# A change to a kernel

A Trainium2 kernel in raw Bass. Each change is traced through the code before it is run; then its result is given, and at the end why.

## The inputs

From the reference program:

~~~python
kernel_name = 'mk_vit_tower_cls_d1_tok_img768_r4_5011b3'
~~~

The reference program's inputs, by name, type and shape:

~~~text
x: float32 [32, 1, 96, 96]
cls_tok: float32 [1, 1, 192]
L0_tok_W: float32 [192, 256]
L0_attn_ln1_w: float32 [192]
L0_attn_ln1_b: float32 [192]
L0_attn_ln2_w: float32 [192]
L0_attn_ln2_b: float32 [192]
L0_attn_decay: float32 [192]
L0_attn_first: float32 [192]
L0_attn_Wk_a: float32 [192, 192]
L0_attn_Wv_a: float32 [192, 192]
L0_attn_Wr_a: float32 [192, 192]
L0_attn_Wo_a: float32 [192, 192]
L0_attn_Wk_f: float32 [768, 192]
L0_attn_Wv_f: float32 [192, 768]
L0_attn_Wr_f: float32 [192, 192]
L0_ffn_router_w: float32 [16, 192]
L0_ffn_router_b: float32 [16]
L0_ffn_corr_bias: float32 [16]
L0_ffn_gWg: float32 [16, 192, 96]
L0_ffn_gbg: float32 [16, 96]
L0_ffn_gWu: float32 [16, 192, 96]
L0_ffn_gbu: float32 [16, 96]
L0_ffn_gWd: float32 [16, 96, 192]
L0_ffn_gbd: float32 [16, 192]
L0_ffn_sWg: float32 [192, 192]
L0_ffn_sbg: float32 [192]
L0_ffn_sWu: float32 [192, 192]
L0_ffn_sbu: float32 [192]
L0_ffn_sWd: float32 [192, 192]
L0_ffn_sbd: float32 [192]
~~~

## The kernel

This version passes the check below. Parts that the changes do not touch are left out, as marked.

~~~python
from contextlib import ExitStack
import concourse.bass as bass
from concourse import mybir
F32, F32R, I32 = mybir.dt.float32, mybir.dt.float32r, mybir.dt.int32
ALU, ACT = mybir.AluOpType, mybir.ActivationFunctionType
AXX = mybir.AxisListType.X
BATCH, SIDE, PATCH, C = 32, 6, 16, 192
T = SIDE * SIDE + 1
PIX = PATCH * PATCH
GROUPS = 4
IMGS = BATCH // GROUPS
N = IMGS * T
TILES = 3
TP = -(-N // TILES // 2) * 2
TS = [0, (N - TP) // 4 * 2, N - TP]
HID = 4 * C
UPS = HID // 128
EXPERTS, INNER, EGROUPS, TOPG, TOPK = 16, 96, 4, 2, 4
EPG = EXPERTS // EGROUPS
ECH = EXPERTS * INNER // 128
SCH = 2
SCALE = 2.5
EPS = 1e-5
NEG = -1e38
CROWS = 65
CLS = 33
RSQRT_SEED = float(0x5F3759DF)
NB = N // 2
WK = N + NB
BLOCKS = (slice(0, N), slice(N, WK))
def _pieces():
    yield ("cls", CLS, 1, C, False)
    yield ("mask", CLS, 1, N, False)
    yield from ((m, 128, 2, 128 + 3 * 64, True) for m in ("k", "v", "r"))
    yield ("rf", 128, 2, C, True)
    yield from ((f"up{i}", 128, 2, HID // 2, True) for i in range(2))
    yield ("router", 128, 2, EXPERTS, True)
    yield ("sgu", 128, 2, 2 * C, True)
    yield ("bd", CROWS, 1, C, False)
    yield from ((f"sel{i}", CROWS, ECH // 2, 128, False) for i in range(2))
    yield from ((f"egu{i}", 128, 2, 512, True) for i in range(ECH // 2))
WHOLE = [("tok", 128, 2), ("o", 128, 2), ("down", 128, UPS), ("sd", INNER, SCH), ("ed", 128, ECH)]
PIECES = list(_pieces())
PIECE_AT = {p[0]: n for n, p in enumerate(PIECES)}
RING, RING_COLS = 4, 2 * 512
def build(nc, A):
    ctx = ExitStack()
    with ctx:
        def sb(name, shape, dt=F32):
            return ctx.enter_context(nc.sbuf_tensor(name, shape, dt))
        def pb(name, shape):
            return ctx.enter_context(nc.psum_tensor(name, shape, F32))
        def sem(name):
            return ctx.enter_context(nc.semaphore(name))
        per_group, raised_before = {}, {}
        def counted(name, n, before_first=0):
            s = sem(name)
            per_group[s] = n
            raised_before[s] = before_first
            return s
        def at(s, g, n):
            return g * per_group[s] + (raised_before[s] + n)
        hi = {p[0]: sb(f"hi_{p[0]}", [p[1], p[2], p[3]], F32R) for p in PIECES}
        lo = {p[0]: sb(f"lo_{p[0]}", [p[1], p[2], p[3]], F32R) for p in PIECES if p[4]}
        whole = {name: sb(f"w_{name}", [p, n, C]) for name, p, n in WHOLE}
        raw = [sb(f"raw{i}", [128, RING_COLS]) for i in range(RING)]
        ident = sb("ident", [128, 128], F32R)
        ones_e = sb("ones_e", [TP, EXPERTS])
        columns = sb("columns", [128, sum(n for _, n in COLUMNS)])
        column, k = {}, 0
        for name, n in COLUMNS:
# ... lines 72 to 79 left out
        before = router_rows[:, 2 * EXPERTS:].rearrange("p (i j) -> p i j", j=EGROUPS)
# ... lines 81 to 91 left out
        stack_e = sb("stack_e", [128, 3, N], F32R)
        small = [None, *(dict((n, sb(n + i, shape, dt)) for n, shape, dt in (
            ("stats", [TP, TILES, 6], F32), ("mv", [TP, TILES, 2], F32), ("var", [TP, 2, TILES], F32),
            ("rstd", [TP, 2, TILES], F32), ("ny", [TP, 2, TILES], F32), ("seed", [TP, 2, TILES], I32),
            ("shift", [TP, 2, TILES], F32))) for i in "123")]
        K, KF, V, R = (sb(n, [128, WK]) for n in ("K", "KF", "V", "R"))
        M = [sb("Mf", [128, WK + 1]), sb("Mb", [128, WK + 1])]
        E1 = [sb("E1f", [128, WK]), sb("E1b", [128, WK])]
        SB = [sb("SBf", [128, WK + 1]), sb("SBb", [128, WK + 1])]
        SA = [sb("SAf", [128, WK + 1]), sb("SAb", [128, WK + 1])]
        top, own = sb("top", [128, WK]), sb("own", [128, WK])
        Z = sb("Z", [128, 2, N])
        AFTER = (slice(1, WK + 1), slice(0, WK))
        BEFORE = (slice(0, WK), slice(1, WK + 1))
        act, hid = sb("act", [128, 2, N]), sb("hid", [128, 2, N])
        relu, mix_hid = sb("relu", [128, N]), sb("mix_hid", [128, 2, N])
        sc, sfc, tmp_e, sel_e, eqs = (sb(n, [TP, TILES, EXPERTS]) for n in ("sc", "sfc", "tmp_e", "sel_e", "eqs"))
        pa, pb2, pc, pd = (sb(n, [TP, TILES, EGROUPS]) for n in ("pa", "pb2", "pc", "pd"))
        cmp1, cmp2 = (sb(n, [TP, TILES, EGROUPS, EGROUPS]) for n in ("cmp1", "cmp2"))
        top8 = sb("top8", [TP, TILES, 8])
        cnt = sb("cnt", [TP, TILES])
        ones48 = sb("ones48", [TP, TILES, CROWS])
        c48 = sb("c48", [TP, TILES, CROWS], F32R)
        cT = sb("cT", [CROWS, N], F32R)
        PF = pb("PF", [128, 2, 512])
        PQ = pb("PQ", [128, 512])
        PG = pb("PG", [128, 3, 512])
        PA = pb("PA", [128, 2, 512])
# ... lines 120 to 122 left out
        consts_done = sem("consts_done")
        setup_v = sem("setup_v")
        whole_in = {name: sem(f"in_{name}") for name, _, _ in WHOLE}
        rstd_ready, act_norm, norm_ready, pe_transposed, act_high, act_full, stack_ready = (
            [None, *(counted(f"{n}{i}", k) for i in (1, 2, 3))] for n, k in (
                ("rstd_ready", 1), ("act_norm", TILES), ("norm_ready", 1), ("pe_transposed", 2),
                ("act_high", 2), ("act_full", 2), ("stack_ready", 2)))
        pat_in = counted("pat_in", 16)
        pe_tok = counted("pe_tok", 1)
# ... lines 132 to 165 left out
        block = ctx.enter_context(nc.Block())
        BANKS = ((0, 0, 2), (1, 2, 3))
        def rows(P, bank, a, b):
            return P[0:TP, bank, 0:(b - a) * C].rearrange("p (t c) -> p t c", c=C)
        def tile_out(P, t):
            return P[0:TP, t // 2, (t % 2) * C:(t % 2 + 1) * C]
        def since(engine, s, g):
            if not (isinstance(g, int) and g == 0):
                engine.wait_ge(s, at(s, g, 0))
        @block.sync
        def _(sp):
            def piece(n):
                name, prt, slots, cols, _ = PIECES[n]
                if n >= RING:
                    sp.wait_ge(lo_done, n - RING + 1)
                sp.dma_start(raw[n % RING][0:prt, 0:slots * cols],
                             A[f"w_{name}"]).then_inc(raw_in[n % RING], 16)
            def unsplit(name):
                sp.dma_start(whole[name][:, :, :], A[f"w_{name}"]).then_inc(whole_in[name], 16)
            def patches(g):
                sp.dma_start(pat[:, :, :], A["patches"][bass.ds(g, 1)].rearrange("a p k n -> (a p) k n")).then_inc(pat_in, 16)
            def store(g):
                sp.wait_ge(out_ready, at(out_ready, g, 2))
                for t in range(TILES):
                    skip = TS[t - 1] + TP - TS[t] if t else 0
                    sp.dma_start(A["out"][bass.ds(g, 1), TS[t] + skip:TS[t] + TP, :].rearrange("a p c -> (a p) c"),
                                 rows_out[skip:TP, t, :]).then_inc(out_stored, 16)
            patches(0)
            unsplit("tok")
            for n in range(4):
                piece(n)
            unsplit("o")
            for n in range(4, 8):
                piece(n)
            unsplit("down")
            sp.wait_ge(pe_tok, at(pe_tok, 0, 1))
            patches(1)
            for n in range(8, 10):
                piece(n)
            unsplit("sd")
            for n in range(10, 13):
                piece(n)
            unsplit("ed")
            for n in range(13, len(PIECES)):
                piece(n)
            with sp.Fori(2, GROUPS) as g:
                sp.wait_ge(pe_tok, at(pe_tok, g - 1, 1))
                patches(g)
            with sp.Fori(0, GROUPS) as g:
                store(g)
            sp.wait_ge(out_stored, at(out_stored, GROUPS, 0))
        @block.gpsimd
        def _(pool):
            for n, (name, prt, slots, cols, has_lo) in enumerate(PIECES):
                src = raw[n % RING][0:prt, 0:slots * cols].rearrange("p (s c) -> p s c", s=slots)
                pool.wait_ge(hi_done, n + 1)
                if n:
                    pool.wait_ge(lo_done, n)
                if name in ("bd", "cls"):
                    low = slice(32, 64) if name == "bd" else slice(32, CLS)
                    nc.gpsimd.tensor_tensor(hi[name][low, :, :], src[low], hi[name][low, :, :].bitcast(F32),
                                            ALU.subtract).then_inc(lo_done, 1)
                elif not has_lo:
                    nc.gpsimd.memset(nothing[:, n:n + 1], 0.0).then_inc(lo_done, 1)
                else:
                    nc.gpsimd.tensor_tensor(lo[name][:, :, :], src, hi[name][:, :, :].bitcast(F32),
                                            ALU.subtract).then_inc(lo_done, 1)
        def advance(tracks, order):
            for track, upto in order:
                if track not in tracks:
                    continue
                if isinstance(upto, int):
                    for _ in range(upto):
                        next(tracks[track], None)
                else:
                    for name in tracks[track]:
                        if name == upto:
                            break
            for rest in tracks.values():
                for _ in rest:
                    pass
        def pipeline(engine, tracks, order):
            advance({name: tracks[name](engine, 0) for name in ("F", "W") if name in tracks}, order)
            advance({"F": tracks["F"](engine, 1), "M": tracks["M"](engine, 0)}, order)
            with engine.Fori(0, GROUPS - 2) as g:
                advance({"Y": tracks["Y"](engine, g), "M": tracks["M"](engine, g + 1), "F": tracks["F"](engine, g + 2)}, order)
            advance({"Y": tracks["Y"](engine, GROUPS - 2), "M": tracks["M"](engine, GROUPS - 1, False)}, order)
            advance({"Y": tracks["Y"](engine, GROUPS - 1)}, order)
        def act_high_parts(act_e):
            for n, (name, prt, slots, cols, _) in enumerate(PIECES):
                act_e.wait_ge(raw_in[n % RING], 16 * (n // RING + 1))
                nc.scalar.activation(hi[name][:, :, :], raw[n % RING][0:prt, 0:slots * cols].rearrange("p (s c) -> p s c", s=slots),
                                     ACT.Copy).then_inc(hi_done, 1)
                yield
        def act_norm_rows(act_e, g, n, x, col=0):
            for t in range(TILES):
                nc.scalar.activation(norm[n][:, t, 0:C], x[:, t, :], ACT.Identity, bias=small[n]["shift"][:, col, t:t + 1],
                                     scale=small[n]["rstd"][:, col, t:t + 1]).then_inc(act_norm[n], 1)
            act_e.wait_ge(act_norm[n], at(act_norm[n], g, TILES))
            nc.scalar.activation(norm[n][:, :, C:256], norm[n][:, :, 128:C], ACT.Copy).then_inc(norm_ready[n], 1)
        def act_stack(act_e, g, n, affine):
            for k in range(2):
                act_e.wait_ge(pe_transposed[n], at(pe_transposed[n], g, k + 1))
                for dst, done in ((stack[n], act_high[n]), (full[n], act_full[n])):
                    if affine:
                        nc.scalar.activation(dst[:, k, :], PF[:, k, 0:N], ACT.Identity, bias=ln_b[:, n - 1, k:k + 1],
                                             scale=ln_w[:, n - 1, k:k + 1]).then_inc(done, 1)
                    else:
                        nc.scalar.activation(dst[:, k, :], PF[:, k, 0:N], ACT.Copy).then_inc(done, 1)
# ... lines 275 to 310 left out
        def act_mid(act_e, g, beside=True):
# ... lines 312 to 364 left out
        def _(act_e):
            act_e.dma_start(columns[:, :], A["columns"]).then_inc(consts_in, 16)
            act_e.dma_start(router_rows[:, :], A["router_rows"].broadcast_to([TP, 2 * EXPERTS + EGROUPS * EGROUPS])).then_inc(consts_in, 16)
            high = act_high_parts(act_e)
            def weights(act_e, g):
                yield from high
            pipeline(act_e, {"F": act_front, "M": act_mid, "Y": act_experts, "W": weights}, ACT_ORDER)
        V_ = nc.vector
        def stepper(v, g, sem, spare):
            count, spares = [0], [0]
            def step(ins):
                count[0] += 1
                ins.then_inc(sem, 1)
            def settle():
                v.wait_ge(sem, at(sem, g, count[0]))
            def do(ins):
                step(ins)
                settle()
            def settle_apart():
                settle()
                V_.memset(spare[:, spares[0]:spares[0] + 1], 0.0)
                spares[0] += 1
            return step, settle, do, settle_apart, count
        def moments(steps, n, x):
            step, settle, do, settle_apart, _ = steps
            stats, mv, var = (small[n][k] for k in ("stats", "mv", "var"))
            for t in range(TILES):
                step(V_.bn_stats(stats[:, t, :], x[:, t, :]))
            settle_apart()
            for t in range(TILES):
                step(V_.bn_aggr(mv[:, t, :], stats[:, t, :]))
            yield
            settle()
            step(V_.tensor_scalar(var[:, 0, :], mv[:, :, 1], EPS, None, ALU.add))
            yield
            settle()
        def rsqrt(steps, n, cols):
            step, settle, do, _, _ = steps
            var, rstd, ny, seed = (small[n][k][:, 0:cols, :] for k in ("var", "rstd", "ny", "seed"))
            step(V_.tensor_scalar(seed, var.bitcast(I32), 1, None, ALU.logical_shift_right))
            yield
            settle()
            step(V_.tensor_scalar(rstd.bitcast(I32), seed, -1.0, RSQRT_SEED, ALU.mult, ALU.add))
            yield
            settle()
            for _ in range(3):
                step(V_.tensor_tensor(ny, rstd, rstd, ALU.mult))
                yield
                settle()
                step(V_.scalar_tensor_tensor(ny, ny, -0.5, var, ALU.mult, ALU.mult))
                yield
                settle()
                step(V_.scalar_tensor_tensor(rstd, ny, 1.5, rstd, ALU.add, ALU.mult))
                yield
                settle()
        def shift_rows(n):
            V_.scalar_tensor_tensor(small[n]["shift"][:, 0, :], small[n]["mv"][:, :, 0], -1.0, small[n]["rstd"][:, 0, :],
                                    ALU.mult, ALU.mult).then_inc(rstd_ready[n], 1)
        def split_low(v, g, n):
            v.wait_ge(act_high[n], at(act_high[n], g, 2))
            v.wait_ge(act_full[n], at(act_full[n], g, 2))
            V_.tensor_tensor(stack[n][:, 2, :], full[n][:, 0, :], stack[n][:, 0, :].bitcast(F32), ALU.subtract).then_inc(stack_ready[n], 1)
            up = slice(64, 128)
            V_.tensor_tensor(stack[n][up, 1, :], full[n][up, 1, :], stack[n][up, 1, :].bitcast(F32), ALU.subtract).then_inc(stack_ready[n], 1)
        def dve_front(v, g):
            steps = stepper(v, g, front_step, spare_v[:, 0:4])
            step, settle, do, settle_apart, count = steps
            mv, var, rstd, shift = (small[1][k] for k in ("mv", "var", "rstd", "shift"))
            v.wait_ge(tok_out, at(tok_out, g, 2))
            yield from moments(steps, 1, h0)
            step(V_.reciprocal(var[:, 1, :], var[:, 0, :]))
            yield
            settle()
            step(V_.tensor_tensor(var[:, 1, :], var[:, 1, :], mv[:, :, 1], ALU.mult))
            yield
            settle()
            do(V_.tensor_scalar(var[:, 1, :], var[:, 1, :], EPS, None, ALU.add))
            yield from rsqrt(steps, 1, 2)
            step(V_.tensor_tensor(rstd[:, 1, :], rstd[:, 0, :], rstd[:, 1, :], ALU.mult))
            yield
            settle()
            V_.scalar_tensor_tensor(shift[:, :, :], mv[:, None, :, 0].broadcast_to([TP, 2, TILES]), -1.0, rstd[:, :, :],
                                    ALU.mult, ALU.mult).then_inc(rstd_ready[1], 1)
            yield "ln1"
            split_low(v, g, 1)
            yield "tr1"
            def run(x, d):
                return x if d == 0 else x[:, ::-1]
# ... lines 453 to 521 left out
            for z, x in ((Z[:, 0, :], (slice(0, 128), BLOCKS[0])),
                         (Z[0:64, 1, 0:NB], (slice(0, 64), BLOCKS[1])), (Z[64:128, 1, NB:N], (slice(64, 128), BLOCKS[1]))):
                V_.tensor_tensor(z, K[x], top[x], ALU.mult).then_inc(z_ready, 1)
            yield "z"
            v.wait_ge(pe_o, at(pe_o, g, 1))
# ... lines 527 to 531 left out
            settle()
            V_.tensor_tensor(base[:, :, :], h0[:, :, :], x1[:, :, :], ALU.add).then_inc(x1_ready, 1)
            assert count[0] == per_group[front_step], count
            yield "x1"
        def dve_mid(v, g, beside=True):
            steps = stepper(v, g, mid_step, spare_v[:, 4:8])
            step, settle, do, settle_apart, count = steps
            v.wait_ge(x1_ready, at(x1_ready, g, 1))
            yield from moments(steps, 2, x1)
            yield from rsqrt(steps, 2, 1)
            shift_rows(2)
            yield "ln2"
            split_low(v, g, 2)
            yield "tr2"
# ... lines 546 to 553 left out
            yield
            settle()
            yield from moments(steps, 3, h1)
            yield from rsqrt(steps, 3, 1)
            shift_rows(3)
            yield "ln3"
            split_low(v, g, 3)
            yield "tr3"
            v.wait_ge(pe_router, at(pe_router, g, 1))
            E3 = [TP, TILES, EXPERTS]
            V_.tensor_tensor(sc[:, :, :], PQ[0:TP, 0:TILES * EXPERTS].rearrange("p (t e) -> p t e", e=EXPERTS),
                             rbias[:, None, :].broadcast_to(E3), ALU.add).then_inc(logits_ready, 1)
            yield "logits"
            v.wait_ge(act_score, at(act_score, g, 1))
            do(V_.tensor_scalar(sc[:, :, :], sc[:, :, :], 1.0, 0.5, ALU.add, ALU.mult))
            step(V_.tensor_tensor(sfc[:, :, :], sc[:, :, :], cbias[:, None, :].broadcast_to(E3), ALU.add))
            yield
            settle()
            quad = sfc[:, :, :].rearrange("p t (g e) -> p t g e", e=EPG)
            q = [quad[:, :, :, i] for i in range(EPG)]
            P_, S_ = tmp_e[:, :, 0:EGROUPS], tmp_e[:, :, EGROUPS:2 * EGROUPS]
            step(V_.tensor_tensor(pa[:, :, :], q[0], q[1], ALU.max))
            step(V_.tensor_tensor(pb2[:, :, :], q[0], q[1], ALU.min))
            step(V_.tensor_tensor(pc[:, :, :], q[2], q[3], ALU.max))
            step(V_.tensor_tensor(pd[:, :, :], q[2], q[3], ALU.min))
            settle()
            step(V_.tensor_tensor(P_, pa[:, :, :], pc[:, :, :], ALU.max))
            step(V_.tensor_tensor(S_, pa[:, :, :], pc[:, :, :], ALU.min))
            do(V_.tensor_tensor(pb2[:, :, :], pb2[:, :, :], pd[:, :, :], ALU.max))
            step(V_.tensor_tensor(S_, S_, pb2[:, :, :], ALU.max))
            yield
            settle()
            step(V_.tensor_tensor(pa[:, :, :], P_, S_, ALU.add))
            yield
            settle()
            G4 = [TP, TILES, EGROUPS, EGROUPS]
            other, mine = pa[:, :, None, :].broadcast_to(G4), pa[:, :, :, None].broadcast_to(G4)
            step(V_.tensor_tensor(cmp1[:, :, :, :], other, mine, ALU.is_gt))
            step(V_.tensor_tensor(cmp2[:, :, :, :], other, mine, ALU.is_equal))
            yield
            settle()
            step(V_.tensor_tensor(cmp2[:, :, :, :], cmp2[:, :, :, :], before[:, None, :, :].broadcast_to(G4), ALU.mult))
            yield
            settle()
            step(V_.tensor_tensor(cmp1[:, :, :, :], cmp1[:, :, :, :], cmp2[:, :, :, :], ALU.add))
            yield
            settle()
            step(V_.tensor_reduce(pa[:, :, :], cmp1[:, :, :, :], AXX, ALU.add))
            yield
            settle()
            step(V_.tensor_scalar(pa[:, :, :], pa[:, :, :], float(TOPG), None, ALU.is_lt))
            yield
            settle()
            step(V_.tensor_tensor(quad, quad, pa[:, :, :, None].broadcast_to([TP, TILES, EGROUPS, EPG]), ALU.mult))
            settle_apart()
            for t in range(TILES):
                step(V_.max(top8[:, t, :], sfc[:, t, :]))
            yield
            settle()
            fourth = top8[:, :, TOPK - 1:TOPK].broadcast_to(E3)
            step(V_.tensor_tensor(sel_e[:, :, :], sfc[:, :, :], fourth, ALU.is_gt))
            step(V_.tensor_tensor(eqs[:, :, :], sfc[:, :, :], fourth, ALU.is_equal))
            yield
            settle()
            step(V_.tensor_reduce(cnt[:, :], sel_e[:, :, :], AXX, ALU.add))
            yield
            settle()
            for t in range(TILES):
                step(V_.tensor_tensor_scan(tmp_e[:, t, :], ones_e[:, :], eqs[:, t, :], cnt[:, t:t + 1], ALU.mult, ALU.add))
            yield
            settle()
            step(V_.scalar_tensor_tensor(tmp_e[:, :, :], tmp_e[:, :, :], float(TOPK), eqs[:, :, :], ALU.is_le, ALU.mult))
            yield
            settle()
            step(V_.tensor_tensor(sel_e[:, :, :], sel_e[:, :, :], tmp_e[:, :, :], ALU.add))
            yield
            settle()
            step(V_.tensor_tensor(sc[:, :, :], sc[:, :, :], sel_e[:, :, :], ALU.mult))
            yield
            settle()
            step(V_.tensor_reduce(cnt[:, :], sc[:, :, :], AXX, ALU.add))
# ... lines 635 to 641 left out
            yield
            settle()
            since(v, pe_cT, g)
            step(V_.tensor_copy(c48[:, :, 0:EXPERTS], sc[:, :, :]))
            do(V_.tensor_copy(c48[:, :, 2 * EXPERTS:3 * EXPERTS], sc[:, :, :]))
            V_.tensor_tensor(c48[:, :, EXPERTS:2 * EXPERTS], sc[:, :, :], c48[:, :, 0:EXPERTS].bitcast(F32),
                             ALU.subtract).then_inc(c_ready, 1)
            assert count[0] == per_group[mid_step], count
            yield "routed"
        def dve_experts(v, g):
            yield "load"
            for n in range(SCH + ECH):
# ... lines 654 to 658 left out
                else:
                    bias = eub[:, n - SCH:n - SCH + 1]
                    first_bank, j = 2 * n % 3, n - SCH
                    if first_bank < 2:
                        gates = act[:, i, :].rearrange("p (h n) -> p h n", h=2)
                        V_.tensor_tensor(gates, gates, PG[:, first_bank:first_bank + 2, N:N + NB], ALU.mult).then_inc(gates_done, 2)
                    else:
                        for h, b in enumerate((2, 0)):
# ... lines 667 to 676 left out
            for bank, a, b in BANKS:
                V_.tensor_tensor(rows_out[:, a:b, :], rows_out[:, a:b, :], rows(PA, bank, a, b), ALU.add).then_inc(out_ready, 1)
            yield "end"
        @block.vector
        def _(v):
            count = [0]
            def setup(ins):
                count[0] += 1
                ins.then_inc(setup_v, 1)
            for d in range(2):
                edge = 0 if d == 0 else WK
                for a in (M[d], SA[d], SB[d]):
                    setup(nc.vector.memset(a[:, edge:edge + 1], 0.0))
            nc.vector.memset(spare_v[:, 2:3], 0.0).then_inc(out_ready, 1)
            nc.vector.memset(spare_v[:, 3:4], 0.0).then_inc(out_stored, 1)
            nc.vector.memset(spare_v[:, 1:2], 0.0).then_inc(pe_down, 1)
            setup(nc.vector.memset(own[:, :], 0.0))
            setup(nc.vector.memset(ones_e[:, :], 1.0))
            setup(nc.vector.memset(Z[:, 1, :], 0.0))
            setup(nc.vector.memset(ones48[:, :, :], 0.0))
            v.wait_ge(setup_v, count[0])
            for row in (3 * EXPERTS, 64):
                setup(nc.vector.memset(ones48[:, :, row:row + 1], 1.0))
            v.wait_ge(setup_v, count[0])
            setup(nc.vector.tensor_copy(c48[:, :, :], ones48[:, :, :]))
            v.wait_ge(consts_in, 16 * 2)
            setup(nc.vector.tensor_copy(ident[:, :], ident32[:, :]))
            setup(nc.vector.tensor_scalar(decay[:, :], decay[:, :], 1.0 / T, None, ALU.mult))
            setup(nc.vector.tensor_scalar(first[:, :], first[:, :], 1.0 / T, None, ALU.mult))
            v.wait_ge(setup_v, count[0])
            for a in (dec_f, dec_b):
                for h, s in enumerate(BLOCKS):
                    setup(nc.vector.tensor_scalar(a[:, s], own[:, s], decay[:, h:h + 1], None, ALU.add))
            v.wait_ge(setup_v, count[0])
            setup(nc.vector.memset(dec_f[:, 0:WK:T], NEG))
            nc.vector.memset(dec_b[:, T - 1:WK:T], NEG).then_inc(consts_done, 1)
            v.wait_ge(setup_v, count[0])
            v.wait_ge(consts_done, 1)
            pipeline(v, {"F": dve_front, "M": dve_mid, "Y": dve_experts}, DVE_ORDER)
        mm = nc.tensor.matmul
        def need(pe, name):
            pe.wait_ge(lo_done, PIECE_AT[name] + 1)
        def from_stack(out, x, name, cols, tokens=slice(0, N), opens=True, more=False):
            w_hi, w_lo = hi[name], lo[name]
            for p, slot in enumerate((0, 1, 0)):
                mm(out, w_hi[:, slot, cols], x[:, p, tokens], start=(opens and p == 0), stop=False, skip_group_check=True)
            for p in range(2):
                last = mm(out, w_lo[:, p, cols], x[:, p, tokens], start=False, stop=(p == 1 and not more), skip_group_check=True)
            return last
        def rows_from_stack(out, opens, x, name, cols):
            w_hi, w_lo = hi[name], lo[name]
            for t in range(TILES):
                for p, slot in enumerate((0, 1, 0)):
                    mm(out(t), x[:, p, TS[t]:TS[t] + TP], w_hi[:, slot, cols],
                       start=(p == 0 and t in opens), stop=False, skip_group_check=True)
                for p in range(2):
                    last = mm(out(t), x[:, p, TS[t]:TS[t] + TP], w_lo[:, p, cols],
                              start=False, stop=(p == 1), skip_group_check=True)
            return last
        def down(P, src, w, start, stop):
            for t in range(TILES):
                last = mm(tile_out(P, t), src[:, TS[t]:TS[t] + TP], w, start=start and t != 1, stop=stop, skip_group_check=True)
            return last
        def transposes(pe, g, n):
            pe.wait_ge(norm_ready[n], at(norm_ready[n], g, 1))
            for k in range(2):
                for t in range(TILES):
                    last = nc.tensor.transpose(PF[:, k, TS[t]:TS[t] + TP], norm[n][:, t, k * 128:(k + 1) * 128], ident32[0:TP, 0:TP])
                last.then_inc(pe_transposed[n], 1)
        def pe_front(pe, g):
# ... lines 747 to 761 left out
            for n, name in enumerate(("k", "v", "r")):
# ... lines 763 to 767 left out
                P = PF[:, n % 2, :]
# ... lines 769 to 783 left out
        def pe_mid(pe, g, beside=True):
# ... lines 785 to 795 left out
            def up(m):
                need(pe, f"up{m // 3}")
                if m == 0:
                    since(pe, act_cT, g)
                else:
                    pe.wait_ge(act_relu, at(act_relu, g, m))
                from_stack(PQ[:, 0:N], stack[2], f"up{m // 3}", slice(m % 3 * 128, (m % 3 + 1) * 128)).then_inc(pe_up, 1)
            def mix(m):
                if m == 0:
                    pe.wait_ge(act_rf, at(act_rf, g, 1))
                pe.wait_ge(act_square, at(act_square, g, m + 1))
                down(PF, mix_hid[:, m % 2, :], whole["down"][:, m, :], m == 0, m == UPS - 1).then_inc(pe_mix, 1)
# ... lines 808 to 824 left out
        def pe_experts(pe, g):
# ... lines 826 to 832 left out
            def units(n, u):
                P = PG[:, (2 * n + u) % 3, :]
                if n < SCH:
                    name, first_col, width = "sgu", n * 2 * INNER, INNER
                    need(pe, name)
                else:
                    j = n - SCH
                    name, first_col, width = f"egu{j // 2}", (j % 2) * 256, 128
                    need(pe, name)
                    mm(P[:, N:N + NB], hi[f"sel{j // 6}"][:, j % 6, :], cT[:, u * NB:(u + 1) * NB], start=True, stop=True)
                from_stack(P[0:width, 0:N], stack_e, name, slice(first_col + u * width, first_col + (u + 1) * width)
                           ).then_inc(pe_value if u else pe_gate, 1)
            def expert_down(n):
                w = whole["sd"][:, n, :] if n < SCH else whole["ed"][:, n - SCH, :]
                pe.wait_ge(hid_ready, at(hid_ready, g, n + 1))
                down(PA, hid[0:(INNER if n < SCH else 128), n % 2, :], w, n == 0, n == SCH + ECH - 1).then_inc(pe_down, 1)
# ... lines 849 to 879 left out
        def _(pe):
            pipeline(pe, {"F": pe_front, "M": pe_mid, "Y": pe_experts}, PE_ORDER)
COLUMNS = (("ln_w", 4), ("ln_b", 4), ("decay", 2), ("first", 2), ("egb", ECH), ("eub", ECH), ("sgb", SCH), ("sub", SCH), ("ident", 128))
FRONT_STEPS, MID_STEPS = 52, 75
def _order(*parts):
    entries = (e.split(":") for part in parts for e in part.split())
    return [(track, int(step) if step.isdigit() else step) for track, step in entries]
PE_ORDER = _order(
# ... lines 888 to 899 left out
    "Y:e11 M:logits",
    "Y:e12 F:o",
    "Y:e13",
)
ACT_ORDER = _order(
    "W:2 F:tok W:4 Y:load Y:e0 M:ln2",
    "Y:e1 M:tr2 F:ln1 W:1",
    "Y:e2 W:2",
# ... lines 908 to 917 left out
    "Y:e13",
)
DVE_ORDER = _order(
    "M:ln2 F:8",
    "Y:e0 F:ln1",
    "Y:e1 M:tr2",
    "Y:e2",
# ... lines 925 to 930 left out
    "Y:e9 F:1 M:ln3",
    "Y:e10 F:5 M:tr3",
    "Y:e11 F:z M:logits",
    "Y:e12 M:10",
    "Y:e13 F:x1 M:routed",
)
def _stack(w):
    import numpy as np
    wt = w.T
    return np.stack([wt[0:128], np.concatenate([wt[128:192]] * 2)], axis=1)
def _by_channel(x):
    import numpy as np
    x = x.reshape(C)
    return np.stack([x[0:128], np.concatenate([x[128:192]] * 2)], axis=1)
def kernel(**inputs):
# ... lines 946 to 948 left out
    I = {k: np.asarray(v) for k, v in inputs.items()}
# ... lines 950 to 958 left out
    p = np.arange(ECH * 128) // INNER
    sel = np.concatenate([(p == np.arange(EXPERTS)[:, None])] * 2 + [np.zeros((CROWS - 2 * EXPERTS, ECH * 128), bool)]).astype(np.float32)
    a["w_sel0"], a["w_sel1"] = sel[:, :ECH * 64], sel[:, ECH * 64:]
    before = (np.arange(EGROUPS)[None, :] < np.arange(EGROUPS)[:, None]).astype(np.float32)
    a["router_rows"] = np.concatenate([I["L0_ffn_router_b"].reshape(-1), I["L0_ffn_corr_bias"].reshape(-1), before.reshape(-1)])[None]
    col = {"ident": np.eye(128, dtype=np.float32)}
    for n in "wb":
# ... lines 966 to 992 left out
    for name, prt, slots, cols, _ in PIECES:
# ... lines 994 to 996 left out
    A = {k: nc.dram_tensor(f"in_{k}", arrays[f"in_{k}"].shape, F32, kind="ExternalInput").ap() for k in a}
    A["out"] = nc.dram_tensor("out", (GROUPS, N, C), F32, kind="ExternalOutput").ap()
# ... lines 999 to 1002 left out
~~~

## The check

Each version is built for the chip and then run in the instruction-level simulator with its race detector on. The run must end, and the outputs must be finite and agree with the reference within bounds. A version can fail by a data race, a semaphore race, a deadlock, NaN or inf, wrong values, a read of memory that it has not written, or a refusal by the build. The simulator fills memory that was never written with NaN and refuses most reads of bytes that still belong to an earlier tile.

## Change 1, to the kernel above

~~~diff
--- before.py
+++ after.py
@@ -24,7 +24,8 @@
 NEG = -1e38
 CROWS = 65
 CLS = 33
-RSQRT_SEED = float(0x5F3759DF)
+PAD, TAKEN = -1e30, -2e30
+SLOTS = EXPERTS + 8 - TOPK
 NB = N // 2
 WK = N + NB
 BLOCKS = (slice(0, N), slice(N, WK))
@@ -65,7 +66,6 @@
         whole = {name: sb(f"w_{name}", [p, n, C]) for name, p, n in WHOLE}
         raw = [sb(f"raw{i}", [128, RING_COLS]) for i in range(RING)]
         ident = sb("ident", [128, 128], F32R)
-        ones_e = sb("ones_e", [TP, EXPERTS])
         columns = sb("columns", [128, sum(n for _, n in COLUMNS)])
         column, k = {}, 0
         for name, n in COLUMNS:
@@ -92,8 +92,8 @@
         stack_e = sb("stack_e", [128, 3, N], F32R)
         small = [None, *(dict((n, sb(n + i, shape, dt)) for n, shape, dt in (
             ("stats", [TP, TILES, 6], F32), ("mv", [TP, TILES, 2], F32), ("var", [TP, 2, TILES], F32),
-            ("rstd", [TP, 2, TILES], F32), ("ny", [TP, 2, TILES], F32), ("seed", [TP, 2, TILES], I32),
-            ("shift", [TP, 2, TILES], F32))) for i in "123")]
+            ("rstd", [TP, 2, TILES], F32), ("shift", [TP, 2, TILES], F32))) for i in "123")]
+        minus_half = sb("minus_half", [TP, 2, TILES])
         K, KF, V, R = (sb(n, [128, WK]) for n in ("K", "KF", "V", "R"))
         M = [sb("Mf", [128, WK + 1]), sb("Mb", [128, WK + 1])]
         E1 = [sb("E1f", [128, WK]), sb("E1b", [128, WK])]
@@ -105,10 +105,12 @@
         BEFORE = (slice(0, WK), slice(1, WK + 1))
         act, hid = sb("act", [128, 2, N]), sb("hid", [128, 2, N])
         relu, mix_hid = sb("relu", [128, N]), sb("mix_hid", [128, 2, N])
-        sc, sfc, tmp_e, sel_e, eqs = (sb(n, [TP, TILES, EXPERTS]) for n in ("sc", "sfc", "tmp_e", "sel_e", "eqs"))
-        pa, pb2, pc, pd = (sb(n, [TP, TILES, EGROUPS]) for n in ("pa", "pb2", "pc", "pd"))
-        cmp1, cmp2 = (sb(n, [TP, TILES, EGROUPS, EGROUPS]) for n in ("cmp1", "cmp2"))
-        top8 = sb("top8", [TP, TILES, 8])
+        sc, sfc = (sb(n, [TP, TILES, EXPERTS]) for n in ("sc", "sfc"))
+        kept, left = (sb(n, [TP, TILES, SLOTS]) for n in ("kept", "left"))
+        pair_max, pair_sum = (sb(n, [TP, TILES, EGROUPS, 2]) for n in ("pair_max", "pair_sum"))
+        apart, beside_sum, group_score, rank = (sb(n, [TP, TILES, EGROUPS]) for n in ("apart", "beside_sum", "group_score", "rank"))
+        ahead = sb("ahead", [TP, TILES, EGROUPS, EGROUPS])
+        top8, wanted = (sb(n, [TP, TILES, 8]) for n in ("top8", "wanted"))
         cnt = sb("cnt", [TP, TILES])
         ones48 = sb("ones48", [TP, TILES, CROWS])
         c48 = sb("c48", [TP, TILES, CROWS], F32R)
@@ -123,9 +125,9 @@
         consts_done = sem("consts_done")
         setup_v = sem("setup_v")
         whole_in = {name: sem(f"in_{name}") for name, _, _ in WHOLE}
-        rstd_ready, act_norm, norm_ready, pe_transposed, act_high, act_full, stack_ready = (
+        var_ready, pool_rstd, rstd_ready, act_norm, norm_ready, pe_transposed, act_high, act_full, stack_ready = (
             [None, *(counted(f"{n}{i}", k) for i in (1, 2, 3))] for n, k in (
-                ("rstd_ready", 1), ("act_norm", TILES), ("norm_ready", 1), ("pe_transposed", 2),
+                ("var_ready", 1), ("pool_rstd", 1), ("rstd_ready", 1), ("act_norm", TILES), ("norm_ready", 1), ("pe_transposed", 2),
                 ("act_high", 2), ("act_full", 2), ("stack_ready", 2)))
         pat_in = counted("pat_in", 16)
         pe_tok = counted("pe_tok", 1)
@@ -214,8 +216,7 @@
             with sp.Fori(0, GROUPS) as g:
                 store(g)
             sp.wait_ge(out_stored, at(out_stored, GROUPS, 0))
-        @block.gpsimd
-        def _(pool):
+        def pool_low_parts(pool):
             for n, (name, prt, slots, cols, has_lo) in enumerate(PIECES):
                 src = raw[n % RING][0:prt, 0:slots * cols].rearrange("p (s c) -> p s c", s=slots)
                 pool.wait_ge(hi_done, n + 1)
@@ -230,6 +231,23 @@
                 else:
                     nc.gpsimd.tensor_tensor(lo[name][:, :, :], src, hi[name][:, :, :].bitcast(F32),
                                             ALU.subtract).then_inc(lo_done, 1)
+                yield
+        def pool_root(pool, g, n, cols):
+            pool.wait_ge(var_ready[n], at(var_ready[n], g, 1))
+            nc.gpsimd.tensor_tensor(small[n]["rstd"][:, 0:cols, :], small[n]["var"][:, 0:cols, :],
+                                    minus_half[:, 0:cols, :], ALU.pow).then_inc(pool_rstd[n], 1)
+        def pool_front(pool, g):
+            if isinstance(g, int) and g == 0:
+                pool.wait_ge(consts_done, 1)
+            pool_root(pool, g, 1, 2)
+            yield "ln1"
+        def pool_mid(pool, g, beside=True):
+            pool_root(pool, g, 2, 1)
+            yield "ln2"
+            pool_root(pool, g, 3, 1)
+            yield "ln3"
+        def pool_experts(pool, g):
+            yield "end"
         def advance(tracks, order):
             for track, upto in order:
                 if track not in tracks:
@@ -251,6 +269,12 @@
                 advance({"Y": tracks["Y"](engine, g), "M": tracks["M"](engine, g + 1), "F": tracks["F"](engine, g + 2)}, order)
             advance({"Y": tracks["Y"](engine, GROUPS - 2), "M": tracks["M"](engine, GROUPS - 1, False)}, order)
             advance({"Y": tracks["Y"](engine, GROUPS - 1)}, order)
+        @block.gpsimd
+        def _(pool):
+            low = pool_low_parts(pool)
+            def weights(pool, g):
+                yield from low
+            pipeline(pool, {"F": pool_front, "M": pool_mid, "Y": pool_experts, "W": weights}, POOL_ORDER)
         def act_high_parts(act_e):
             for n, (name, prt, slots, cols, _) in enumerate(PIECES):
                 act_e.wait_ge(raw_in[n % RING], 16 * (n // RING + 1))
@@ -395,29 +419,13 @@
                 step(V_.bn_aggr(mv[:, t, :], stats[:, t, :]))
             yield
             settle()
-            step(V_.tensor_scalar(var[:, 0, :], mv[:, :, 1], EPS, None, ALU.add))
-            yield
-            settle()
-        def rsqrt(steps, n, cols):
-            step, settle, do, _, _ = steps
-            var, rstd, ny, seed = (small[n][k][:, 0:cols, :] for k in ("var", "rstd", "ny", "seed"))
-            step(V_.tensor_scalar(seed, var.bitcast(I32), 1, None, ALU.logical_shift_right))
-            yield
-            settle()
-            step(V_.tensor_scalar(rstd.bitcast(I32), seed, -1.0, RSQRT_SEED, ALU.mult, ALU.add))
-            yield
-            settle()
-            for _ in range(3):
-                step(V_.tensor_tensor(ny, rstd, rstd, ALU.mult))
-                yield
+            if n == 1:
+                step(V_.tensor_scalar(var[:, 1, :], mv[:, :, 1], 1.0 + EPS, EPS * EPS, ALU.mult, ALU.add))
                 settle()
-                step(V_.scalar_tensor_tensor(ny, ny, -0.5, var, ALU.mult, ALU.mult))
-                yield
-                settle()
-                step(V_.scalar_tensor_tensor(rstd, ny, 1.5, rstd, ALU.add, ALU.mult))
-                yield
-                settle()
-        def shift_rows(n):
+            V_.tensor_scalar(var[:, 0, :], mv[:, :, 1], EPS, None, ALU.add).then_inc(var_ready[n], 1)
+            yield
+        def shift_rows(v, g, n):
+            v.wait_ge(pool_rstd[n], at(pool_rstd[n], g, 1))
             V_.scalar_tensor_tensor(small[n]["shift"][:, 0, :], small[n]["mv"][:, :, 0], -1.0, small[n]["rstd"][:, 0, :],
                                     ALU.mult, ALU.mult).then_inc(rstd_ready[n], 1)
         def split_low(v, g, n):
@@ -432,17 +440,7 @@
             mv, var, rstd, shift = (small[1][k] for k in ("mv", "var", "rstd", "shift"))
             v.wait_ge(tok_out, at(tok_out, g, 2))
             yield from moments(steps, 1, h0)
-            step(V_.reciprocal(var[:, 1, :], var[:, 0, :]))
-            yield
-            settle()
-            step(V_.tensor_tensor(var[:, 1, :], var[:, 1, :], mv[:, :, 1], ALU.mult))
-            yield
-            settle()
-            do(V_.tensor_scalar(var[:, 1, :], var[:, 1, :], EPS, None, ALU.add))
-            yield from rsqrt(steps, 1, 2)
-            step(V_.tensor_tensor(rstd[:, 1, :], rstd[:, 0, :], rstd[:, 1, :], ALU.mult))
-            yield
-            settle()
+            v.wait_ge(pool_rstd[1], at(pool_rstd[1], g, 1))
             V_.scalar_tensor_tensor(shift[:, :, :], mv[:, None, :, 0].broadcast_to([TP, 2, TILES]), -1.0, rstd[:, :, :],
                                     ALU.mult, ALU.mult).then_inc(rstd_ready[1], 1)
             yield "ln1"
@@ -538,8 +536,7 @@
             step, settle, do, settle_apart, count = steps
             v.wait_ge(x1_ready, at(x1_ready, g, 1))
             yield from moments(steps, 2, x1)
-            yield from rsqrt(steps, 2, 1)
-            shift_rows(2)
+            shift_rows(v, g, 2)
             yield "ln2"
             split_low(v, g, 2)
             yield "tr2"
@@ -554,8 +551,7 @@
             yield
             settle()
             yield from moments(steps, 3, h1)
-            yield from rsqrt(steps, 3, 1)
-            shift_rows(3)
+            shift_rows(v, g, 3)
             yield "ln3"
             split_low(v, g, 3)
             yield "tr3"
@@ -569,66 +565,46 @@
             step(V_.tensor_tensor(sfc[:, :, :], sc[:, :, :], cbias[:, None, :].broadcast_to(E3), ALU.add))
             yield
             settle()
-            quad = sfc[:, :, :].rearrange("p t (g e) -> p t g e", e=EPG)
-            q = [quad[:, :, :, i] for i in range(EPG)]
-            P_, S_ = tmp_e[:, :, 0:EGROUPS], tmp_e[:, :, EGROUPS:2 * EGROUPS]
-            step(V_.tensor_tensor(pa[:, :, :], q[0], q[1], ALU.max))
-            step(V_.tensor_tensor(pb2[:, :, :], q[0], q[1], ALU.min))
-            step(V_.tensor_tensor(pc[:, :, :], q[2], q[3], ALU.max))
-            step(V_.tensor_tensor(pd[:, :, :], q[2], q[3], ALU.min))
-            settle()
-            step(V_.tensor_tensor(P_, pa[:, :, :], pc[:, :, :], ALU.max))
-            step(V_.tensor_tensor(S_, pa[:, :, :], pc[:, :, :], ALU.min))
-            do(V_.tensor_tensor(pb2[:, :, :], pb2[:, :, :], pd[:, :, :], ALU.max))
-            step(V_.tensor_tensor(S_, S_, pb2[:, :, :], ALU.max))
-            yield
-            settle()
-            step(V_.tensor_tensor(pa[:, :, :], P_, S_, ALU.add))
+            pairs = sfc[:, :, :].rearrange("p t (g q i) -> p t g q i", g=EGROUPS, i=2)
+            step(V_.tensor_tensor(pair_max[:, :, :, :], pairs[:, :, :, :, 0], pairs[:, :, :, :, 1], ALU.max))
+            step(V_.tensor_tensor(pair_sum[:, :, :, :], pairs[:, :, :, :, 0], pairs[:, :, :, :, 1], ALU.add))
+            yield
+            settle()
+            step(V_.tensor_tensor(apart[:, :, :], pair_max[:, :, :, 0], pair_max[:, :, :, 1], ALU.add))
+            step(V_.tensor_tensor(beside_sum[:, :, :], pair_sum[:, :, :, 0], pair_sum[:, :, :, 1], ALU.max))
+            yield
+            settle()
+            step(V_.tensor_tensor(group_score[:, :, :], apart[:, :, :], beside_sum[:, :, :], ALU.max))
             yield
             settle()
             G4 = [TP, TILES, EGROUPS, EGROUPS]
-            other, mine = pa[:, :, None, :].broadcast_to(G4), pa[:, :, :, None].broadcast_to(G4)
-            step(V_.tensor_tensor(cmp1[:, :, :, :], other, mine, ALU.is_gt))
-            step(V_.tensor_tensor(cmp2[:, :, :, :], other, mine, ALU.is_equal))
-            yield
-            settle()
-            step(V_.tensor_tensor(cmp2[:, :, :, :], cmp2[:, :, :, :], before[:, None, :, :].broadcast_to(G4), ALU.mult))
-            yield
-            settle()
-            step(V_.tensor_tensor(cmp1[:, :, :, :], cmp1[:, :, :, :], cmp2[:, :, :, :], ALU.add))
-            yield
-            settle()
-            step(V_.tensor_reduce(pa[:, :, :], cmp1[:, :, :, :], AXX, ALU.add))
-            yield
-            settle()
-            step(V_.tensor_scalar(pa[:, :, :], pa[:, :, :], float(TOPG), None, ALU.is_lt))
-            yield
-            settle()
-            step(V_.tensor_tensor(quad, quad, pa[:, :, :, None].broadcast_to([TP, TILES, EGROUPS, EPG]), ALU.mult))
+            other, mine = group_score[:, :, None, :].broadcast_to(G4), group_score[:, :, :, None].broadcast_to(G4)
+            step(V_.tensor_tensor(ahead[:, :, :, :], other, mine, ALU.subtract))
+            yield
+            settle()
+            step(V_.tensor_tensor(ahead[:, :, :, :], ahead[:, :, :, :], before[:, None, :, :].broadcast_to(G4), ALU.is_gt))
+            yield
+            settle()
+            step(V_.tensor_reduce(rank[:, :, :], ahead[:, :, :, :], AXX, ALU.add))
+            yield
+            settle()
+            step(V_.tensor_scalar(rank[:, :, :], rank[:, :, :], float(TOPG), None, ALU.is_lt))
+            yield
+            settle()
+            step(V_.tensor_tensor(kept[:, :, 0:EXPERTS].rearrange("p t (g e) -> p t g e", e=EPG),
+                                  sfc[:, :, :].rearrange("p t (g e) -> p t g e", e=EPG),
+                                  rank[:, :, :, None].broadcast_to([TP, TILES, EGROUPS, EPG]), ALU.mult))
             settle_apart()
             for t in range(TILES):
-                step(V_.max(top8[:, t, :], sfc[:, t, :]))
-            yield
-            settle()
-            fourth = top8[:, :, TOPK - 1:TOPK].broadcast_to(E3)
-            step(V_.tensor_tensor(sel_e[:, :, :], sfc[:, :, :], fourth, ALU.is_gt))
-            step(V_.tensor_tensor(eqs[:, :, :], sfc[:, :, :], fourth, ALU.is_equal))
-            yield
-            settle()
-            step(V_.tensor_reduce(cnt[:, :], sel_e[:, :, :], AXX, ALU.add))
-            yield
-            settle()
+                step(V_.max(top8[:, t, :], kept[:, t, 0:EXPERTS]))
+            yield
+            settle()
+            do(V_.tensor_copy(wanted[:, :, 0:TOPK], top8[:, :, 0:TOPK]))
             for t in range(TILES):
-                step(V_.tensor_tensor_scan(tmp_e[:, t, :], ones_e[:, :], eqs[:, t, :], cnt[:, t:t + 1], ALU.mult, ALU.add))
-            yield
-            settle()
-            step(V_.scalar_tensor_tensor(tmp_e[:, :, :], tmp_e[:, :, :], float(TOPK), eqs[:, :, :], ALU.is_le, ALU.mult))
-            yield
-            settle()
-            step(V_.tensor_tensor(sel_e[:, :, :], sel_e[:, :, :], tmp_e[:, :, :], ALU.add))
-            yield
-            settle()
-            step(V_.tensor_tensor(sc[:, :, :], sc[:, :, :], sel_e[:, :, :], ALU.mult))
+                step(V_.match_replace(left[:, t, :], wanted[:, t, :], kept[:, t, :], TAKEN))
+            yield
+            settle()
+            step(V_.scalar_tensor_tensor(sc[:, :, :], left[:, :, 0:EXPERTS], TAKEN, sc[:, :, :], ALU.is_equal, ALU.mult))
             yield
             settle()
             step(V_.tensor_reduce(cnt[:, :], sc[:, :, :], AXX, ALU.add))
@@ -642,8 +618,9 @@
             yield
             settle()
             since(v, pe_cT, g)
-            step(V_.tensor_copy(c48[:, :, 0:EXPERTS], sc[:, :, :]))
-            do(V_.tensor_copy(c48[:, :, 2 * EXPERTS:3 * EXPERTS], sc[:, :, :]))
+            for k in (0, 2):
+                step(V_.tensor_copy(c48[:, :, k * EXPERTS:(k + 1) * EXPERTS], sc[:, :, :]))
+            settle()
             V_.tensor_tensor(c48[:, :, EXPERTS:2 * EXPERTS], sc[:, :, :], c48[:, :, 0:EXPERTS].bitcast(F32),
                              ALU.subtract).then_inc(c_ready, 1)
             assert count[0] == per_group[mid_step], count
@@ -691,7 +668,9 @@
             nc.vector.memset(spare_v[:, 3:4], 0.0).then_inc(out_stored, 1)
             nc.vector.memset(spare_v[:, 1:2], 0.0).then_inc(pe_down, 1)
             setup(nc.vector.memset(own[:, :], 0.0))
-            setup(nc.vector.memset(ones_e[:, :], 1.0))
+            setup(nc.vector.memset(minus_half[:, :, :], -0.5))
+            setup(nc.vector.memset(kept[:, :, EXPERTS:SLOTS], PAD))
+            setup(nc.vector.memset(wanted[:, :, TOPK:8], PAD))
             setup(nc.vector.memset(Z[:, 1, :], 0.0))
             setup(nc.vector.memset(ones48[:, :, :], 0.0))
             v.wait_ge(setup_v, count[0])
@@ -880,7 +859,7 @@
         def _(pe):
             pipeline(pe, {"F": pe_front, "M": pe_mid, "Y": pe_experts}, PE_ORDER)
 COLUMNS = (("ln_w", 4), ("ln_b", 4), ("decay", 2), ("first", 2), ("egb", ECH), ("eub", ECH), ("sgb", SCH), ("sub", SCH), ("ident", 128))
-FRONT_STEPS, MID_STEPS = 52, 75
+FRONT_STEPS, MID_STEPS = 37, 41
 def _order(*parts):
     entries = (e.split(":") for part in parts for e in part.split())
     return [(track, int(step) if step.isdigit() else step) for track, step in entries]
@@ -900,6 +879,10 @@
     "Y:e11 M:logits",
     "Y:e12 F:o",
     "Y:e13",
+)
+POOL_ORDER = _order(
+    "W:2 F:ln1 W:4 M:ln2",
+    "W:6 F:ln1 M:ln3",
 )
 ACT_ORDER = _order(
     "W:2 F:tok W:4 Y:load Y:e0 M:ln2",
@@ -959,7 +942,7 @@
     p = np.arange(ECH * 128) // INNER
     sel = np.concatenate([(p == np.arange(EXPERTS)[:, None])] * 2 + [np.zeros((CROWS - 2 * EXPERTS, ECH * 128), bool)]).astype(np.float32)
     a["w_sel0"], a["w_sel1"] = sel[:, :ECH * 64], sel[:, ECH * 64:]
-    before = (np.arange(EGROUPS)[None, :] < np.arange(EGROUPS)[:, None]).astype(np.float32)
+    before = np.where(np.arange(EGROUPS)[None, :] < np.arange(EGROUPS)[:, None], -np.finfo(np.float32).tiny, 0).astype(np.float32)
     a["router_rows"] = np.concatenate([I["L0_ffn_router_b"].reshape(-1), I["L0_ffn_corr_bias"].reshape(-1), before.reshape(-1)])[None]
     col = {"ident": np.eye(128, dtype=np.float32)}
     for n in "wb":
~~~

### Trace

1. The diff, in order:
 - Constants: `RSQRT_SEED` goes; `PAD`, `TAKEN`, `SLOTS = 16 + 8 - 4 = 20` arrive.
 - Buffers: `ones_e`, `ny`, `seed`, `tmp_e`, `sel_e`, `eqs`, `pa`..`pd`, `cmp1`, `cmp2` go; `minus_half`, `kept`, `left`, `pair_max`, `pair_sum`, `apart`, `beside_sum`, `group_score`, `rank`, `ahead`, `wanted` arrive. All are small.
 - Semaphores: `var_ready[1..3]` and `pool_rstd[1..3]`, one per group, starting at 0.
 - GpSimd: the weight loop becomes `pool_low_parts`; `pool_root`, `pool_front`, `pool_mid`, `pool_experts` are new and run under `pipeline` with `POOL_ORDER`.
 - VectorE: `moments` increments `var_ready`; `rsqrt` goes; `shift_rows` and `dve_front` wait on `pool_rstd`; the routing is rewritten.
 - Setup memsets; `FRONT_STEPS, MID_STEPS = 37, 41`; `before` becomes minus the smallest normal fp32 or 0.

2. Do the step counts still agree? Front: `moments` had 3 + 3 + 1 = 7 steps. It still has 7, since `var[:, 1, :]` is stepped and `var[:, 0, :]` is not. Removed are reciprocal 1, multiply 1, `do` 1, rsqrt 2 + 9 = 11 and multiply 1, so 15; 52 - 15 = 37. Mid: two `moments` lose 1 each and two rsqrt lose 22. Routing from the pair stage to the masked `sc` goes from 28 to 18. 75 - 2 - 22 - 10 = 41. Both asserts hold as far as the printed lines change them.

3. Are the new buffers written before they are read? `kept[:, :, 16:20]` and `wanted[:, :, 4:8]` get `PAD` in setup; `kept[:, :, 0:16]` is written by the masked multiply and `wanted[:, :, 0:4]` by the copy. `v.wait_ge(setup_v, count[0])` closes the setup side for VectorE. For GpSimd, `minus_half` is written before `consts_done` rises, and VectorE waits for `setup_v` at the full preceding count before the `dec_b` memset that raises it. `pool.wait_ge(consts_done, 1)` therefore covers that read.

4. Is the routing arithmetic the same? The sum of the two largest of four is the maximum over a sum across pairs (`apart`) and a sum inside a pair (`beside_sum`), which is complete. A tie gives difference 0, greater than -tiny for an earlier group and not greater than 0 otherwise, so ties rank by index. `match_replace` takes the four values once each, and four `PAD` entries meet four `PAD` slots. No fault appears here.

5. Is the Pool arithmetic legal as to memory? `small[n]["rstd"]`, `var` and `minus_half` are SBUF, and the Trainium skill's GPSIMD page only bars PSUM. For n = 1 both columns of `var` are read. Column 1 is stepped on VectorE just before the column 0 write that increments `var_ready`, with `settle()` between them, so its completion is awaited. The skill does not say anything about `ALU.pow`.

6. First trip, group 0 of GpSimd: tracks are F(0) and W. `W:2` handles `cls` and `mask`, then `F:ln1` waits `consts_done >= 1` and `var_ready[1] >= at(s, 0, 1) = 1`. Can this starve the weight ring? Pieces 4 and 5 need `lo_done >= 1` and `>= 2`, both reached. ACT takes `W:2 F:tok W:4`, thus pieces 0 to 5, which need no third `lo_done`. DVE in this phase has only F(0): `moments` raises `var_ready[1]` to 1, then awaits `pool_rstd[1] >= 1`. Given `tok_out` (its producer is left out), the Pool advances, then drains all 19 pieces. On the printed lines this phase has no circular wait.

7. Second phase: `advance({"F": tracks["F"](engine, 1), "M": tracks["M"](engine, 0)}, order)`. `POOL_ORDER` is `W:2 F:ln1 W:4 M:ln2 W:6 F:ln1 M:ln3`. W is not in the tracks and is skipped, so the Pool stream is: `F:ln1` first, `pool_root(pool, 1, 1, 2)`, which waits `var_ready[1] >= at(s, 1, 1) = 1*1 + 0 + 1 = 2`. Only afterwards comes `M:ln2`, `pool_root(pool, 0, 2, 1)`, which is what raises `pool_rstd[2]`.

8. The same phase on VectorE: `DVE_ORDER` begins `"M:ln2 F:8"`. `M:ln2` runs `dve_mid(v, 0)` until it yields `"ln2"`. Integer-free yields inside `moments` carry None and do not stop it. So the stream holds `moments(steps, 2, x1)`, raising `var_ready[2]` to 1, and then `shift_rows(v, g, 2)`, with `v.wait_ge(pool_rstd[2], at(pool_rstd[2], 0, 1))`, a wait for 1. The lines up to this yield are printed in full.

9. Does anything let either one through? VectorE stands at `pool_rstd[2] >= 1`. Its sole increment is in the Pool's `M:ln2`, behind the Pool's wait for `var_ready[1] >= 2`. The second increment of `var_ready[1]` is in `dve_front(v, 1)`, which `F:8` issues after `M:ln2` on VectorE. `var_ready[1]` holds 1 from group 0; `counted` is given no `before_first`, and no setup memset raises it. Each stream executes its waits in program order. The cycle is closed: VectorE waits for the Pool, the Pool waits for VectorE.

10. Could the first phase have left the Pool's F track at another place? `pipeline` builds a new `tracks["F"](engine, 1)` for this call, so `F:ln1` really does run group 1's root first. The old version had no such wait on VectorE, since its root was computed in its own stream.

11. A remaining place: `F:8` now counts different yields. `dve_front` yields twice in `moments`, then `"ln1"`, then `"tr1"`, so eight steps pass both, and the later `F:ln1` would run that generator to its end. This moves VectorE's waits on `pe_o` and others ahead of the mid and expert work. Its consequences run through left-out lines, and it lies after the stop in step 9.

12. Weighing: buffers, counts and routing close. The cycle of step 9 is met in the second phase on every schedule, because it depends only on the program order of two in-order streams. The forecast is that VectorE and GpSimd stop against each other, after group 0's front part, before any output is stored.

Verdict before the run: it deadlocks (chance of passing: 4 in 100).

### Result

The version deadlocked.

~~~text
DeadlockException: Deadlock detected!
simulate(): machine quiescent with 43 timeline(s) still parked — deadlock:
  core 0 I-1960: parked on SemWait { wait: SyncWait { sync_type: semaphore, id: 127, ant_name: Some("norm_ready2"), wait_mode: sem_ge_imm, wait_value: Some(1), wait_reg: None }, receive_overhead_ns: 29 }
  core 0 I-197: parked on SemWait { wait: SyncWait { sync_type: semaphore, id: 114, ant_name: Some("var_ready1"), wait_mode: sem_ge_imm, wait_value: Some(2), wait_reg: None }, receive_overhead_ns: 35 }
  core 0 I-314: parked on SemWait { wait: SyncWait { sync_type: semaphore, id: 121, ant_name: Some("rstd_ready2"), wait_mode: sem_ge_imm, wait_value: Some(1), wait_reg: None }, receive_overhead_ns: 8 }
[cut]
~~~

## Trying a fix

Step 9 found it: I-197 is the Pool's wait for var_ready1 at 2; I-1960 and I-314, on norm_ready2 and rstd_ready2, lack group 0's root. The Pool must take M:ln2 first. Step 11's shortened yields also need restoring, for F:8.

~~~diff
--- before.py
+++ after.py
@@ -424,5 +424,6 @@
                 settle()
             V_.tensor_scalar(var[:, 0, :], mv[:, :, 1], EPS, None, ALU.add).then_inc(var_ready[n], 1)
-            yield
+            for _ in range(12):
+                yield
         def shift_rows(v, g, n):
             v.wait_ge(pool_rstd[n], at(pool_rstd[n], g, 1))
@@ -882,6 +883,5 @@
 )
 POOL_ORDER = _order(
-    "W:2 F:ln1 W:4 M:ln2",
-    "W:6 F:ln1 M:ln3",
+    "W:2 M:ln2 F:ln1 M:ln3",
 )
 ACT_ORDER = _order(
~~~

Pool and VectorE now both take M:ln2, F:ln1, M:ln3. The eleven added yields stand for those of rsqrt, so F:8 ends before "ln1". They issue nothing, so 37 and 41 stand. M:10 in the routing stops before "routed". The open risks are Pool's pow, match_replace and a race on rstd across groups, whose reuse still appears ordered through ACT and var_ready. Chance of passing: 83 in 100.

The patched version passed the check.

The run confirms that the version with both hunks ends with right values; it was not run on a chip. The new order cures the cycle, and no part of the change is given up. The dropped `W` entries change nothing, since `advance` drains that track. No run tested either hunk alone, so the need for the bare yields is not proven.

## Why change 1 failed

The deciding rule comes from the code: each engine meets its waits in program order, so the waits of engines that signal each other must close no cycle in any phase. Before the change VectorE computed the root in its own stream and the Pool had no wait on it. A chip would likely hang too (not run); the Trainium skill's page on debugging hangs lists unsatisfiable semaphore waits as a cause.

The trace in hindsight. Steps 7 to 9 decided it: the Pool's first wait in the second phase is for 2, and the message confirms both the semaphore and the value. VectorE's own wait on `pool_rstd[2]` is not among the printed lines of the message; it follows from the code, and the parked waits on `norm_ready2` and `rstd_ready2` fit it. Recounted: 52 - 15 = 37, 75 - 2 - 22 - 10 = 41, routing 28 to 18, 19 pieces.

Step 6 rested on the left-out producer of `tok_out`; the wait for 2 fits a first phase that got through. Step 11's second trouble, `F:8` passing `"ln1"` and `"tr1"`, was not reached in the failing run. The patched version does not have it, since thirteen yields now stand before `"ln1"`; whether the new Pool order with only the two yields of change 1's `moments` would hang was not run, and depends on left-out lines.

To carry over. When work moves to another engine that runs the same interleaved tracks, list both engines' waits and increments for each phase, with absent tracks dropped from the order, and check that the waits close no cycle: no engine may wait for a signal that the other raises only after one that the first has yet to give. A wait for a later group's signal, placed too early, is one way to close such a cycle. Recheck integer yield counts in the order strings when yields are removed.
